# A change to a kernel

A Trainium2 kernel in raw Bass. Each change is traced through the code before it is run; then its result is given, and at the end why.

## The inputs

From the reference program:

~~~python
kernel_name = 'mk_seq_postln_d1_jaxref_r8_d40c00'
~~~

The reference program's inputs, by name, type and shape:

~~~text
L0_attn_x: float32 [4, 1024, 128]
L0_attn_W_dq: float32 [64, 128]
L0_attn_W_uq: float32 [128, 64]
L0_attn_W_dkv: float32 [64, 128]
L0_attn_W_uk: float32 [128, 64]
L0_attn_W_uv: float32 [128, 64]
L0_attn_W_o: float32 [128, 128]
L0_ffn_w_gate: float32 [352, 128]
L0_ffn_w_up: float32 [352, 128]
L0_ffn_w_down: float32 [128, 352]
~~~

## The kernel

This version passes the check below. Parts that the changes do not touch are left out, as marked.

~~~python
from contextlib import ExitStack
import concourse.bass as bass
from concourse import mybir
ALU = mybir.AluOpType
ACT = mybir.ActivationFunctionType
AX = mybir.AxisListType
F32 = mybir.dt.float32
BF16 = mybir.dt.bfloat16
U32 = mybir.dt.uint32
P = 128
HEADS = 16
QUADS = 4
PAIRS = 2
PARTS = 3
SLOTS = PARTS * PARTS
CHUNK = 512
# ... lines 17 to 24 stand in the diff
class Signal:
    def __init__(self, sem, per, by=1):
        self.sem, self.per, self.by = sem, per, by
    def at(self, b, k):
        return (b * self.per + k + 1) * self.by
def build(nc, x, w_dq, w_uq, w_dkv, w_uk, w_uv, w_o, w_gate, w_up, w_down, out):
    B, T, C = x.shape
    LAT = w_dkv.shape[0]
    FF = w_gate.shape[0]
    HS = C // HEADS
    NT = T // P
    NC = T // CHUNK
    PER = CHUNK // P
    FT = (FF + P - 1) // P
    FTAIL = FF - (FT - 1) * P
    FB = FF // BLOCK
    CB = C // BLOCK
# ... lines 42 to 64 stand in the diff
    with ExitStack() as ctx:
        def sb(name, shape, dt=F32):
            return ctx.enter_context(nc.sbuf_tensor(name, shape, dt))
        def ps(name, shape, dt=F32):
            return ctx.enter_context(nc.psum_tensor(name, shape, dt))
        def sig(name, per=1, by=1):
            return Signal(ctx.enter_context(nc.semaphore(name)), per, by)
        ring = [ps(f"ring{i}", [P, 2, CHUNK]) for i in range(3)]
# ... lines 73 to 76 left out
        ident16 = sb("ident16", [P, P], BF16)
        mask_q = sb("mask_q", [P, P], BF16)
        mask_k = sb("mask_k", [P, P], BF16)
# ... lines 80 to 96 left out
        probs = sb("probs", [P, P_RING, 2, CHUNK])
# ... lines 98 to 108 left out
        parts3 = [sb(f"part{n}", [P, 2, T], BF16) for n in range(PARTS)]
        rest = sb("rest", [P, 2, CHUNK])
        q_op = sb("q_op", [P, HEADS, T], BF16)
        k_op = sb("k_op", [P, HEADS, T], BF16)
        v_stage = sb("v_stage", [P, NT, HEADS, HS])
        v_op = sb("v_op", [P, NT, HEADS, 32])
        MX = 2 * PAIRS * NT
        top = sb("top", [P, NC, PAIRS, 2, NT])
# ... lines 117 to 125 left out
        mv = sb("mv", [P, NT, 2])
        rstd = sb("rstd", [P, NT])
        x1 = sb("x1", [P, NT, C])
# ... lines 129 to 143 left out
        h_wide = sb("h_wide", [P, 2, FB])
        h_inv = sb("h_inv", [P, 2, FB])
        h_t = sb("h_t", [P, NT, FT, P])
        z = sb("z", [P, 2, PER, C])
# ... lines 148 to 154 stand in the diff
        ones_in = sig("ones_in")
        prep_mm = sig("prep_mm")
        prep_cp = sig("prep_cp")
        wq_v = sig("wq_v")
        wq_p = sig("wq_p")
        scale_p = sig("scale_p")
        zeroed = sig("zeroed")
        xp_in = sig("xp_in", 1, 16)
# ... lines 163 to 181 stand in the diff
        g_mm, g_exp, g_cp, u_mm, gu_v = [sig(f"g_{n}", NT) for n in ("mm", "exp", "cp", "up", "gu")]
        d_p, s_v, h_p = [sig(f"h_{n}", NT) for n in ("one", "sig", "h")]
# ... lines 184 to 190 stand in the diff
                 "gate": g_cp, "up": gu_v, "ht": ht_cp, "down": z_v}
        block = ctx.enter_context(nc.Block())
        def tile_pos(b, a, s):
            u = a + s // STEPS
            return b + u // QUADS, u % QUADS, s % STEPS
        @block.sync
        def _(sp):
            for dst, src in ((s_dq, w_dq), (s_uq, w_uq), (s_dkv, w_dkv), (s_uk, w_uk), (s_uv, w_uv), (s_o, w_o)):
                sp.dma_start(dst[:, :], src).then_inc(wt_in.sem, 16)
            sp.dma_start(xp[:, :, :], x[0].rearrange("(n p) c -> p n c", p=P)).then_inc(xp_in.sem, 16)
            sp.dma_start(r[:, :, :], x[0].rearrange("(n p) c -> p n c", p=P)).then_inc(r_in.sem, 16)
            sp.wait_ge(zeroed.sem, 7)
            sp.dma_start(k_op[ROWS:ROWS + PARTS, :, :],
# ... lines 204 to 220 stand in the diff
                    sp.dma_start(q_op[ROWS + s:ROWS + s + 1, 4 * a:4 * (a + 1), :].rearrange("o h (n q) -> o (h n) q", q=P),
                                 top_t[MX * s:MX * (s + 1), :]).then_inc(mrow_in.sem, 16)
            for n in range(2):
                scratch_out(0, n)
            for a in range(QUADS):
                operands_in(0, a)
            max_rows_in(0, 0)
            for b in range(B):
                if b > 0:
                    operands_in(b, QUADS - 1)
                if b + 1 < B:
# ... lines 232 to 260 stand in the diff
                sp.wait_ge(stored[c].sem, stored[c].at(B - 1, 0))
        @block.tensor
        def _(pe):
            pe.wait_ge(wt_in.sem, 6 * 16)
            pe.wait_ge(consts.sem, 4)
            nc.tensor.transpose(misc[0:LAT, 0:C], s_uq[:, :], ident[:, :])
            nc.tensor.transpose(misc[:, C:2 * C], s_o[:, :], ident[:, :]).then_inc(prep_mm.sem, 1)
# ... lines 268 to 270 left out
            nc.tensor.matmul(misc[0:LAT, 2 * C:3 * C], s_uv[:, :], o_t[:, :], start=True, stop=True).then_inc(prep_mm.sem, 1)
            pe.wait_ge(prep_cp.sem, 2)
            nc.tensor.matmul(misc[0:LAT, 0:C], s_uk[:, :], aq_t[:, :], start=True, stop=True)
            nc.tensor.matmul(misc[:, C:2 * C], s_dkv[:, :], ve[:, :], start=True, stop=True).then_inc(prep_mm.sem, 1)
            pe.wait_ge(prep_cp.sem, 3)
            nc.tensor.matmul(misc[:, 0:C], s_dkv[:, :], ke_t[:, :], start=True, stop=True).then_inc(prep_mm.sem, 1)
            pe.wait_ge(prep_cp.sem, 4)
            prev = [None]
            def misc_job(kind, b, k):
# ... lines 280 to 282 left out
                if kind == "xt":
                    if k == 0:
                        pe.wait_ge(xp_in.sem, xp_in.at(b, 0))
                    for n in range(PER):
                        last = nc.tensor.transpose(misc[:, n * P:(n + 1) * P], xp[:, PER * k + n, :], ident[:, :])
                    last.then_inc(xt_mm.sem, 1)
# ... lines 289 to 293 left out
                elif kind == "v":
                    for n in range(PER):
                        last = nc.tensor.matmul(misc[:, n * P:(n + 1) * P], x_t[:, (PER * k + n) * P:(PER * k + n + 1) * P],
                                                bv[:, :], start=True, stop=True)
                    last.then_inc(v_mm.sem, 1)
                elif kind == "mt":
                    pe.wait_ge(m_3.sem, m_3.at(b, k))
                    nc.tensor.transpose(misc16[0:PARTS * MX, 0:P], top_parts[:, :, :].rearrange("q s m -> q (s m)"),
                                        ident16[:, :]).then_inc(mt_mm.sem, 1)
                elif kind == "yn":
                    pe.wait_ge(yt_cp.sem, yt_cp.at(b, k))
                    for n in range(PER):
                        last = nc.tensor.transpose(misc[:, n * P:(n + 1) * P], yt[:, k % 2, n * P:(n + 1) * P], ident[:, :])
                    last.then_inc(yn_mm.sem, 1)
                elif kind == "x1t":
                    pe.wait_ge(xq_p.sem, xq_p.at(b, 0))
                    for n in range(PER):
                        t = PER * k + n
                        last = nc.tensor.transpose(misc[:, n * P:(n + 1) * P],
                                                   xq[:, CB * t:CB * (t + 1), :].rearrange("p n k -> p (n k)"), ident[:, :])
                    last.then_inc(x1t_mm.sem, 1)
                elif kind in ("gate", "up"):
                    pe.wait_ge(x1t_cp.sem, x1t_cp.at(b, k // PER))
                    w, s = (wg_t, g_mm) if kind == "gate" else (wu_t, u_mm)
                    nc.tensor.matmul(misc[:, 0:FF], xq_t[:, k * P:(k + 1) * P], w[:, :], start=True, stop=True).then_inc(s.sem, 1)
                elif kind == "ht":
                    pe.wait_ge(hq_p.sem, hq_p.at(b, k))
                    hf = hx[:, k % 2, :, :].rearrange("p n k -> p (n k)")
                    for f in range(FT):
                        w = min(P, FF - f * P)
                        last = nc.tensor.transpose(misc[0:w, f * P:(f + 1) * P], hf[:, f * P:f * P + w], ident[:, :])
                    last.then_inc(ht_mm.sem, 1)
                elif kind == "down":
                    pe.wait_ge(ht_cp.sem, ht_cp.at(b, PER * (k + 1) - 1))
                    for n in range(PER):
                        for f in range(FT):
                            w = min(P, FF - f * P)
                            last = nc.tensor.matmul(misc[:, n * P:(n + 1) * P], h_t[0:w, PER * k + n, f, :], wd_t[0:w, f, :],
                                                    start=(f == 0), stop=(f == FT - 1))
                    last.then_inc(dn_mm.sem, 1)
# ... lines 334 to 382 stand in the diff
            for s in range(STEPS + LEAD):
                if s >= 3:
                    pe.wait_ge(s_max.sem, s - 2)
                score_max(0, s // STEPS, s % STEPS, s % 3)
                if s == STEPS - 1:
                    misc_job("mt", 0, 0)
# ... lines 389 to 404 left out
            for b in range(B + 1):
                for n in range(BODY):
                    if b < B:
                        a, s = n // STEPS, n % STEPS
                        nb, na, ns = tile_pos(b, a, s + STEPS + LEAD)
                        if nb < B:
                            if n < 2 and b == 0:
                                pe.wait_ge(s_max.sem, STEPS + LEAD)
                            else:
                                pn = b * BODY + n - 2
                                pe.wait_ge(t_exp.sem, pn + 1)
                            score_max(nb, na, ns, 2 * n % 3)
                        if nb < B:
                            pe.wait_ge(s_max.sem, b * BODY + n + STEPS + LEAD)
                        else:
# ... lines 420 to 430 stand in the diff
        @block.scalar
        def _(act):
            act.wait_ge(wq_p.sem, 1)
            for n, w in ((0, w_gate), (1, w_up)):
                whole = (FT - 1) * P
                dst = wn[:, CB * FT * n:CB * FT * (n + 1), :].rearrange("p (f n) k -> p f (n k)", f=FT)
                act.dma_start(dst[:, 0:FT - 1, :], w[0:whole].rearrange("(f p) c -> p f c", p=P)).then_inc(ffw_in.sem, 16)
                act.dma_start(dst[0:FTAIL, FT - 1, :], w[whole:FF]).then_inc(ffw_in.sem, 16)
            act.dma_start(wn[:, 2 * FT * CB:, :].rearrange("p n k -> p (n k)"), w_down).then_inc(ffw_in.sem, 16)
            def copies(*pairs):
                for dst, src in pairs:
                    last = nc.scalar.copy(dst, src)
                last.then_inc(prep_cp.sem, 1)
# ... lines 444 to 450 left out
            copies((bk[:, :], misc[:, 0:C]))
            def misc_read(kind, b, k):
                if kind == "xt":
                    act.wait_ge(xt_mm.sem, xt_mm.at(b, k))
                    if b > 0:
                        act.wait_ge(v_mm.sem, v_mm.at(b - 1, 1))
                    nc.scalar.copy(x_t[:, k * CHUNK:(k + 1) * CHUNK], misc[:, :]).then_inc(xt_cp.sem, 1)
                elif kind in "qk":
# ... lines 459 to 465 stand in the diff
                    if b > 0:
                        act.wait_ge(vop_p.sem, vop_p.at(b - 1, QUADS - 1))
                    nc.scalar.copy(v_stage[:, PER * k:PER * (k + 1), :, :].rearrange("p n h d -> p (n h d)"),
                                   misc[:, :]).then_inc(v_cp.sem, 1)
                elif kind == "mt":
                    act.wait_ge(mt_mm.sem, mt_mm.at(b, k))
                    if (b, k) != (0, 0):
                        act.wait_ge(mrow_in.sem, mrow_in.at(b, PARTS * k) - 16)
                    nc.scalar.copy(top_t[:, :], misc16[0:PARTS * MX, 0:P]).then_inc(mt_cp.sem, 1)
                elif kind == "x1t":
                    act.wait_ge(x1t_mm.sem, x1t_mm.at(b, k))
                    if b > 0:
                        act.wait_ge(u_mm.sem, u_mm.at(b - 1, NT - 1))
                    nc.scalar.copy(xq_t[:, k * CHUNK:(k + 1) * CHUNK], misc[:, :]).then_inc(x1t_cp.sem, 1)
# ... lines 480 to 486 left out
                elif kind == "ht":
                    act.wait_ge(ht_mm.sem, ht_mm.at(b, k))
                    if b > 0:
                        act.wait_ge(dn_mm.sem, dn_mm.at(b - 1, k // PER))
# ... lines 491 to 507 stand in the diff
            for kind, k in (("xt", 0), ("xt", 1), ("q", 0), ("q", 1), ("k", 0), ("k", 1), ("v", 0), ("v", 1), ("mt", 0)):
                misc_read(kind, 0, k)
            for n in range(2 * FT):
                f = n % FT
                w = min(P, FF - f * P)
                dst = wg_t if n < FT else wu_t
                act.wait_ge(prep_mm.sem, 5 + n)
                copies((dst[:, f * P:f * P + w], misc[:, 0:w]))
# ... lines 516 to 518 left out
                copies((wd_t[0:w, f, :], misc[0:w, 0:P]))
            for b in range(B + 1):
                for n in range(BODY):
# ... lines 522 to 528 stand in the diff
                            out_copy(b, NC * a - 1)
                        elif a == 0 and b > 0:
                            out_copy(b - 1, QUADS * NC - 1)
                    for kind, d, k in at_step[n]:
                        if 0 <= b + d < B and (b < B or d < 0):
                            misc_read(kind, b + d, k)
        @block.vector
        def _(dve):
            nc.vector.memset(top[:, :, :, :, :], MASKED)
            dve.wait_ge(ffw_in.sem, 5 * 16)
            dve.wait_ge(wq_p.sem, 1)
            nc.vector.tensor_reduce(w_amax[:, :], wn[:, :, :], AX.X, ALU.max, apply_absolute_value=True).then_inc(wq_v.sem, 1)
            def part_rest(b, n):
                dve.wait_ge(p1_cp.sem, p1_cp.at(b, n))
                if b * 4 + n >= 2:
                    dve.wait_ge(p3_p.sem, p3_p.at(b, n) - 2)
# ... lines 545 to 557 stand in the diff
                    dve.wait_ge(m_r2.sem, b * QUADS + a)
                nc.vector.tensor_tensor(top_all[:, :], top[:, 0, :, :, :].rearrange("q p e n -> q (p e n)"),
                                        top[:, 1, :, :, :].rearrange("q p e n -> q (p e n)"), ALU.max).then_inc(m_all.sem, 1)
            for n in range(4):
                part_rest(0, n)
            for s in range(STEPS + LEAD):
                maximum(0, s // STEPS, s % STEPS, s % 3)
# ... lines 565 to 572 left out
            nc.vector.tensor_scalar(w_b[:, :, :], w_b[:, :, :], 1.0, ROUND, ALU.max, ALU.mult).then_inc(wq_v.sem, 1)
            def output(b, k):
# ... lines 575 to 577 left out
                nc.vector.reciprocal(inv[:, :, :], y4[:, :, :, HS]).then_inc(yn_inv.sem, 1)
# ... lines 579 to 581 left out
                nc.vector.tensor_tensor(yq[:, :, :, :], y4[:, :, :, 0:HS],
                                        inv[:, :, :].unsqueeze(3).to_broadcast([P, PER, 4, HS]), ALU.mult).then_inc(yn_mul.sem, 1)
                dve.wait_ge(yn_mul.sem, yn_mul.at(b, k))
                dve.wait_ge(r_in.sem, r_in.at(b, 0))
                rr = r[:, PER * c:PER * (c + 1), 4 * HS * a:4 * HS * (a + 1)]
                nc.vector.tensor_tensor(rr, rr, yq[:, :, :, :].rearrange("p n h d -> p n (h d)"), ALU.add).then_inc(yn_add.sem, 1)
            def norm_stats(b):
                dve.wait_ge(yn_add.sem, yn_add.at(b, QUADS * NC - 1))
                for t in range(NT):
                    last = nc.vector.bn_stats(stats[:, t, :], r[:, t, :])
# ... lines 592 to 604 stand in the diff
                                            ALU.max, apply_absolute_value=True).then_inc(xa_v.sem, 1)
                elif stage == 1:
                    dve.wait_ge(xw_p.sem, xw_p.at(b, 0))
                    if b > 0:
                        dve.wait_ge(xd_p.sem, xd_p.at(b - 1, 0))
                    nc.vector.reciprocal(x_inv[:, :], x_wide[:, :]).then_inc(xi_v.sem, 1)
                else:
                    dve.wait_ge(xd_p.sem, xd_p.at(b, 0))
                    if b > 0:
                        dve.wait_ge(xr_p.sem, xr_p.at(b - 1, 0))
                    nc.vector.tensor_scalar(xc[:, :, :].bitcast(U32), xq[:, :, :].bitcast(U32), 0x7F800000, None,
                                            ALU.bitwise_and).then_inc(xe_v.sem, 1)
                    dve.wait_ge(xe_v.sem, xe_v.at(b, 0))
                    nc.vector.tensor_scalar(xc[:, :, :], xc[:, :, :], 1.0, ROUND, ALU.max, ALU.mult).then_inc(xc_v.sem, 1)
            def up_product(b, t):
# ... lines 620 to 623 left out
                nc.vector.tensor_tensor(gu[:, t % 2, :], misc[:, 0:FF], gs[:, t % 2, :], ALU.mult).then_inc(gu_v.sem, 1)
            def quant_h(b, t, stage):
# ... lines 626 to 641 left out
                elif stage == 3:
# ... lines 643 to 648 left out
                    nc.vector.tensor_scalar(hc[:, n, :, :], hc[:, n, :, :], 1.0, ROUND, ALU.max, ALU.mult).then_inc(hc_v.sem, 1)
            def second_norm(b, c):
                dve.wait_ge(dn_mm.sem, dn_mm.at(b, c))
                if b > 0:
                    dve.wait_ge(stored[c].sem, stored[c].at(b - 1, 0))
                nc.vector.tensor_tensor(z[:, c, :, :], misc[:, :].rearrange("p (n c) -> p n c", n=PER),
                                        x1[:, PER * c:PER * (c + 1), :], ALU.add).then_inc(z_v.sem, 1)
                dve.wait_ge(z_v.sem, z_v.at(b, c))
                for t in range(PER):
                    last = nc.vector.bn_stats(stats2[:, t, :], z[:, c, t, :])
# ... lines 659 to 665 stand in the diff
            for b in range(B + 1):
                for n in range(BODY):
                    a, s = n // STEPS, n % STEPS
                    if b < B:
                        nb, na, ns = tile_pos(b, a, s + STEPS + LEAD)
                        if nb < B:
# ... lines 672 to 674 left out
                    for kind, d, k in at_step[n]:
                        if 0 <= b + d < B and (b < B or d < 0):
                            if kind in ("q", "k"):
                                part_rest(b + d, k + (2 if kind == "k" else 0))
                            elif kind == "yn":
                                output(b + d, k)
                            elif kind == "up":
                                up_product(b + d, k)
                            elif kind == "down":
                                second_norm(b + d, k)
# ... lines 685 to 696 stand in the diff
            for dst, value in ((ident[:, :], 0.0), (mask_q[:, :], 0.0), (mask_k[:, :], 0.0),
                               (v_op[:, :, :, HS + 1:32], 0.0), (v_op[:, :, :, HS:HS + 1], 1.0),
                               (neg_half[:, :], -0.5), (ones_row[:, :], 1.0)):
                nc.gpsimd.memset(dst, value).then_inc(zeroed.sem, 1)
# ... lines 701 to 709 left out
            select(mask_q[:, :], [[-1, P]], ALU.is_ge, MASKED)
            select(mask_k[:, :], [[1, P]], ALU.is_ge, MASKED, sign=-1)
            pool.wait_ge(consts.sem, 3)
            nc.gpsimd.tensor_copy(ident16[:, :], ident[:, :]).then_inc(consts.sem, 1)
# ... lines 714 to 720 stand in the diff
                nc.gpsimd.tensor_tensor(p3, rest[:, n % 2, :], p2, ALU.subtract).then_inc(p3_p.sem, 1)
# ... lines 722 to 728 stand in the diff
                ps_ = [top_parts[:, s, :] for s in range(PARTS)]
                pool.wait_ge(m_all.sem, m_all.at(b, a))
                if b * QUADS + a > 0:
                    pool.wait_ge(mt_mm.sem, b * QUADS + a)
                nc.gpsimd.tensor_scalar(ps_[0], v, -1.0, None, ALU.mult).then_inc(m_1.sem, 1)
# ... lines 734 to 736 left out
                nc.gpsimd.tensor_scalar(ps_[1], t, -1.0, None, ALU.mult).then_inc(m_2.sem, 1)
# ... lines 738 to 740 left out
                nc.gpsimd.tensor_scalar(ps_[2], t, -1.0, None, ALU.mult).then_inc(m_3.sem, 1)
# ... lines 742 to 747 left out
            nc.gpsimd.tensor_scalar(w_scale[:, :], w_amax[:, :], 1.0 / 6.0, 1e-12, ALU.mult, ALU.max).then_inc(scale_p.sem, 1)
            pool.wait_ge(scale_p.sem, 1)
            nc.gpsimd.tensor_scalar(w_wide[:, :], w_scale[:, :], DOWN, None, ALU.mult).then_inc(wq_p.sem, 1)
            pool.wait_ge(wq_v.sem, 2)
            nc.gpsimd.tensor_tensor(w_a[:, :, :], wn[:, :, :], w_inv[:, :].unsqueeze(2).to_broadcast([P, WB, BLOCK]),
                                    ALU.mult).then_inc(wq_p.sem, 1)
# ... lines 754 to 756 left out
            nc.gpsimd.tensor_tensor(w_a[:, :, :], w_a[:, :, :], w_b[:, :, :], ALU.subtract).then_inc(scale_p.sem, 1)
            pool.wait_ge(scale_p.sem, 3)
            nc.gpsimd.tensor_tensor(w_a[:, :, :], w_a[:, :, :], w_scale[:, :].unsqueeze(2).to_broadcast([P, WB, BLOCK]),
                                    ALU.mult).then_inc(wq_p.sem, 1)
            def rstd_of(dst, var, n, ve, rs, b, k):
# ... lines 762 to 777 stand in the diff
                pool.wait_ge(s1.sem, s1.at(b, k))
                nc.gpsimd.tensor_scalar(wide, sc_, DOWN, None, ALU.mult).then_inc(s2.sem, 1)
            def rounded(dst, magic, sc_, ready, s1, s2, s3, b, k):
                pool.wait_ge(ready.sem, ready.at(b, k))
                nc.gpsimd.tensor_tensor(dst, dst, magic, ALU.add).then_inc(s1.sem, 1)
                pool.wait_ge(s1.sem, s1.at(b, k))
                nc.gpsimd.tensor_tensor(dst, dst, magic, ALU.subtract).then_inc(s2.sem, 1)
                pool.wait_ge(s2.sem, s2.at(b, k))
                nc.gpsimd.tensor_tensor(dst, dst, sc_, ALU.mult).then_inc(s3.sem, 1)
            def quant_x(b, stage):
                sh = [P, NT * CB, BLOCK]
                if stage == 0:
                    if b > 0:
                        pool.wait_ge(xi_v.sem, xi_v.at(b - 1, 0))
                    scales(x_amax[:, :], x_sc[:, :], x_wide[:, :], xa_v, xs_p, xw_p, b, 0)
                elif stage == 1:
                    pool.wait_ge(xi_v.sem, xi_v.at(b, 0))
                    if b > 0:
                        pool.wait_ge(x1t_mm.sem, x1t_mm.at(b - 1, 1))
                    nc.gpsimd.tensor_tensor(xq[:, :, :], x1[:, :, :].rearrange("p n (m k) -> p (n m) k", k=BLOCK),
                                            x_inv[:, :].unsqueeze(2).to_broadcast(sh), ALU.mult).then_inc(xd_p.sem, 1)
                else:
                    rounded(xq[:, :, :], xc[:, :, :], x_sc[:, :].unsqueeze(2).to_broadcast(sh), xc_v, xu_p, xr_p, xq_p, b, 0)
            def ffn(b, t, stage):
# ... lines 802 to 806 left out
                elif stage == 1:
                    pool.wait_ge(s_v.sem, s_v.at(b, t))
                    pool.wait_ge(gu_v.sem, gu_v.at(b, t))
                    nc.gpsimd.tensor_tensor(hn.rearrange("p n k -> p (n k)"), gu[:, n, :], eg[:, n, :], ALU.mult).then_inc(h_p.sem, 1)
# ... lines 811 to 814 left out
                elif stage == 3:
                    pool.wait_ge(hi_v.sem, hi_v.at(b, t))
                    if g >= 2:
                        pool.wait_ge(ht_mm.sem, g - 1)
# ... lines 819 to 831 stand in the diff
                    if s == 3:
                        if a == 0 and 0 < b < B:
                            values(b, QUADS - 1)
                        elif a > 0 and b + 1 < B:
                            values(b + 1, a - 1)
                    for kind, d, k in at_step[n]:
# ... lines 838 to 855 stand in the diff
        'L0_ffn_w_gate', 'L0_ffn_w_up', 'L0_ffn_w_down']
def kernel(**inputs):
    import numpy as _np
# ... lines 859 to 863 left out
    for name in _INS:
        a = _np.ascontiguousarray(inputs[name])
        arrays[f"in_{name}_dram"] = a
        args.append(nc.dram_tensor(f"in_{name}_dram", a.shape, _mybir.dt.from_np(a.dtype), kind="ExternalInput").ap())
    shape = arrays["in_L0_attn_x_dram"].shape
    args.append(nc.dram_tensor("out_0_dram", shape, _mybir.dt.float32, kind="ExternalOutput").ap())
# ... lines 870 to 872 left out
~~~

## The check

Each version is built for the chip and then run in the instruction-level simulator with its race detector on. The run must end, and the outputs must be finite and agree with the reference within bounds. A version can fail by a data race, a semaphore race, a deadlock, NaN or inf, wrong values, a read of memory that it has not written, or a refusal by the build. The simulator fills memory that was never written with NaN and refuses most reads of bytes that still belong to an earlier tile. The race detector takes semaphore waits and drains, with what follows from them, as order. Queue order serves between TensorE's matmuls and transposes, except in the row-tile case below; on another engine it does not order a compute instruction's write after an earlier compute instruction's read, whatever the distance. It also counts as data races, when nothing orders them, two engines on one PSUM bank and 32-partition quadrant, reads included; two matmuls from different row tiles of one tiling mode into one bank and quadrant; and two Pool instructions in which different Q7 cores both read or both write the same 16 partitions, the cores being counted from each operand's start partition. A wait on an engine's compute instruction covers its earlier compute instructions. Most reads of SBUF or PSUM bytes last written under another tensor's name are refused, padding included.

## Change 1, to the kernel above

~~~diff
--- before.py
+++ after.py
@@ -17,8 +17,8 @@
 BLOCK = 16
 EPS = 1e-5
 MASKED = -1e30
-LEAD = 9
-STEPS = 24
+LEAD = 6
+STEPS = 18
 P_RING = 6
 ROUND = 1.5 * 2.0 ** 22
 DOWN = 1.0 + 2.0 ** -22
@@ -42,23 +42,38 @@
     ROWS = SLOTS * HS
     SCALE = float(HS) ** -0.5
     BODY = QUADS * STEPS
-    S_LIST = [(i, kc, p) for i in range(NT) for kc in range(i // PER + 1) for p in range(PAIRS)]
-    T_LIST = [(c, j, p) for c in range(NC) for j in range(PER * (c + 1)) for p in range(PAIRS)]
-    Q_PART = [s // PARTS for s in range(SLOTS)]
-    K_PART = [s % PARTS for s in range(SLOTS)]
+    S_LIST = [[(i, kc, p, at, n) for i, kc, at, n in tile] for p in range(PAIRS) for tile in (
+        [(3, 0, 0, 4 * P)], [(0, 0, 0, P), (2, 0, P, 3 * P)], [(1, 0, 0, 2 * P), (5, 1, 2 * P, 2 * P)],
+        [(4, 0, 0, 4 * P)], [(5, 0, 0, 4 * P)], [(6, 0, 0, 4 * P)], [(7, 0, 0, 4 * P)],
+        [(4, 1, 0, P), (6, 1, P, 3 * P)], [(7, 1, 0, 4 * P)])]
+    T_LIST = []
+    for c in range(NC):
+        first = PER * c
+        T_LIST += [[(c, j, p, 0, 4 * P)] for j in range(first + 1) for p in range(PAIRS)]
+        T_LIST += [[(c, first + 1, p, 0, 3 * P), (c, first + 3, p, 3 * P, P)] for p in range(PAIRS)]
+        T_LIST += [[(c, first + 2, p, 2 * P * p, 2 * P) for p in range(PAIRS)]]
+    W_LIST = []
+    for c in range(NC):
+        for j in [*range(PER * c + 2), PER * c + 3, PER * c + 2]:
+            where = {p: (t, at) for t, tile in enumerate(T_LIST) for cc, jj, p, at, n in tile if (cc, jj) == (c, j)}
+            W_LIST.append((max(t for t, _ in where.values()), c, j, where))
+    W_LIST.sort(key=lambda w: w[0])
+    WS = len(W_LIST)
+    FREED = [max(n + 1 for n, w in enumerate(W_LIST) if t in [x for x, _ in w[3].values()]) for t in range(STEPS)]
+    LAST_W = [max(n for n, w in enumerate(W_LIST) if w[1] == c) for c in range(NC)]
     assert len(S_LIST) == STEPS and len(T_LIST) == STEPS
-    jobs = [(4, "yn", -1, QUADS * NC - 1)]
+    jobs = [(3, "yn", -1, QUADS * NC - 1)]
     for a in range(QUADS):
-        jobs.append((STEPS * a + 13, "yn", 0, NC * a))
+        jobs.append((STEPS * a + 9, "yn", 0, NC * a))
         if a < QUADS - 1:
-            jobs.append((STEPS * a + 28, "yn", 0, NC * a + 1))
-    jobs += [(STEPS * a + 17, "mt", (a + 1) // QUADS, (a + 1) % QUADS) for a in range(QUADS)]
-    jobs += [(6, "xt", 1, 0), (7, "xt", 1, 1), (9, "q", 1, 0), (10, "q", 1, 1), (11, "k", 1, 0),
-             (12, "k", 1, 1), (15, "v", 1, 0), (16, "v", 1, 1)]
-    jobs += [(19, "x1t", -1, 0), (20, "x1t", -1, 1)]
+            jobs.append((STEPS * a + 21, "yn", 0, NC * a + 1))
+    jobs += [(STEPS * a + 14, "mt", (a + 1) // QUADS, (a + 1) % QUADS) for a in range(QUADS)]
+    jobs += [(2, "xt", 1, 0), (4, "xt", 1, 1), (5, "q", 1, 0), (7, "q", 1, 1), (8, "k", 1, 0),
+             (10, "k", 1, 1), (11, "v", 1, 0), (12, "v", 1, 1)]
+    jobs += [(13, "x1t", -1, 0), (14, "x1t", -1, 1)]
     for t in range(NT):
-        jobs += [(21 + 8 * t, "gate", -1, t), (22 + 8 * t, "up", -1, t), (32 + 8 * t, "ht", -1, t)]
-    jobs += [(61, "down", -1, 0), (92, "down", -1, 1)]
+        jobs += [(15 + 6 * t, "gate", -1, t), (16 + 6 * t, "up", -1, t), (24 + 6 * t, "ht", -1, t)]
+    jobs += [(45, "down", -1, 0), (69, "down", -1, 1)]
     order = {k: n for n, k in enumerate(["yn", "mt", "xt", "q", "k", "v", "x1t", "down", "ht", "up", "gate"])}
     jobs.sort(key=lambda j: (j[0], order[j[1]]))
     at_step = [[(kind, d, k) for s, kind, d, k in jobs if s == n] for n in range(BODY)]
@@ -148,7 +163,7 @@
         stats2 = sb("stats2", [P, PER, 6])
         mv2 = sb("mv2", [P, PER, 2])
         rstd2 = sb("rstd2", [P, PER])
-        scratch = {w: nc.dram_tensor(f"scratch_{w}", [B, C, SLOTS, T], BF16, kind="Internal").ap() for w in "qk"}
+        scratch = {w: nc.dram_tensor(f"scratch_{w}", [B, C, PARTS, T], BF16, kind="Internal").ap() for w in "qk"}
         wt_in = sig("wt_in")
         ffw_in = sig("ffw_in")
         consts = sig("consts")
@@ -163,19 +178,19 @@
         r_in = sig("r_in", 1, 16)
         xt_mm, xt_cp = sig("xt_mm", 2), sig("xt_cp", 2)
         qk_mm, p1_cp, r1_v, p2_p, p3_p = sig("qk_mm", 4), sig("p1_cp", 4), sig("r1_v", 4), sig("p2_p", 4), sig("p3_p", 4)
-        scr = [sig(f"scr_{n}", SLOTS, 16) for n in "qk"]
-        op_in = [sig(f"op_in{a}", 2, 16) for a in range(QUADS)]
+        scr = [sig(f"scr_{n}", PARTS, 16) for n in "qk"]
+        op_in = [sig(f"op_in{a}", PARTS + SLOTS, 16) for a in range(QUADS)]
         v_mm, v_cp, vop_p = sig("v_mm", 2), sig("v_cp", 2), sig("vop_p", QUADS)
         s_mm, s_max = sig("s_mm", BODY), sig("s_max", BODY)
         m_all, m_1, m_r1, m_2, m_r2, m_3 = [sig(f"m_{n}", QUADS) for n in ("all", "1", "r1", "2", "r2", "3")]
         mt_mm, mt_cp = sig("mt_mm", QUADS), sig("mt_cp", QUADS)
         mrow_in = sig("mrow_in", QUADS * PARTS, 16)
         t_mm, t_exp = sig("t_mm", BODY), sig("t_exp", BODY)
-        av_mm = sig("av_mm", BODY // 2)
+        av_mm = sig("av_mm", QUADS * WS)
         yt_cp = sig("yt_cp", QUADS * NC)
         yn_mm, yn_inv, yn_mul, yn_add = [sig(f"yn_{n}", QUADS * NC) for n in ("mm", "inv", "mul", "add")]
         ln_st, ln_mv, ln_ve, ln_rs = sig("ln_st", 1), sig("ln_mv", 1), sig("ln_ve", 1), sig("ln_rs", 1)
-        x1_p = sig("x1_p", 1)
+        x1_v = sig("x1_v", 1)
         xa_v, xs_p, xw_p, xi_v, xd_p, xe_v, xc_v, xu_p, xr_p, xq_p = [
             sig(f"x_{n}", 1) for n in ("amax", "scale", "wide", "inv", "div", "exp", "magic", "up", "round", "quant")]
         x1t_mm, x1t_cp = sig("x1t_mm", 2), sig("x1t_cp", 2)
@@ -184,7 +199,7 @@
         ha_v, hs_p, hw_p, hi_v, hd_p, he_v, hc_v, hu_p, hr_p, hq_p = [
             sig(f"hq_{n}", NT) for n in ("amax", "scale", "wide", "inv", "div", "exp", "magic", "up", "round", "quant")]
         ht_mm, ht_cp = sig("ht_mm", NT), sig("ht_cp", NT)
-        dn_mm, z_v, z_st, z_mv, z_ve, z_rs, fin_p = [
+        dn_mm, z_v, z_st, z_mv, z_ve, z_rs, fin_v = [
             sig(f"dn_{n}", 2) for n in ("mm", "z", "stats", "mv", "ve", "rstd", "fin")]
         stored = [sig(f"stored{c}", 1, 16) for c in range(2)]
         frees = {"yn": yn_mul, "mt": mt_cp, "xt": xt_cp, "q": r1_v, "k": r1_v, "v": v_cp, "x1t": x1t_cp,
@@ -204,17 +219,22 @@
                          ones_row[:, :].unsqueeze(1).to_broadcast([PARTS, HEADS, T])).then_inc(ones_in.sem, 16)
             def scratch_out(b, n):
                 sp.wait_ge(p3_p.sem, p3_p.at(b, 2 * n + 1))
-                for slot, part in enumerate((Q_PART, K_PART)[n]):
-                    sp.dma_start(scratch["qk"[n]][b, :, slot], parts3[part][:, n, :]).then_inc(scr[n].sem, 16)
+                for part in range(PARTS):
+                    sp.dma_start(scratch["qk"[n]][b, :, part], parts3[part][:, n, :]).then_inc(scr[n].sem, 16)
             def operands_in(b, a):
                 if a == 0:
                     for s in scr:
-                        sp.wait_ge(s.sem, s.at(b, SLOTS - 1))
+                        sp.wait_ge(s.sem, s.at(b, PARTS - 1))
                 if b > 0:
                     sp.wait_ge(t_mm.sem, t_mm.at(b - 1, STEPS * (a + 1) - 1))
-                for which, dst in (("q", q_op), ("k", k_op)):
-                    sp.dma_start(dst[0:ROWS, 4 * a:4 * (a + 1), :],
-                                 scratch[which][b, 4 * HS * a:4 * HS * (a + 1)].rearrange("(h d) s t -> (d s) h t", d=HS)).then_inc(op_in[a].sem, 16)
+                rows = HS * PARTS
+                q, k = [scratch[w][b, 4 * HS * a:4 * HS * (a + 1)].rearrange("(h d) s t -> d s h t", d=HS) for w in "qk"]
+                for i in range(PARTS):
+                    sp.dma_start(k_op[rows * i:rows * (i + 1), 4 * a:4 * (a + 1), :],
+                                 k.rearrange("d s h t -> (d s) h t")).then_inc(op_in[a].sem, 16)
+                    for j in range(PARTS):
+                        sp.dma_start(q_op[rows * i + j:rows * (i + 1):PARTS, 4 * a:4 * (a + 1), :],
+                                     q[:, i]).then_inc(op_in[a].sem, 16)
             def max_rows_in(b, a):
                 sp.wait_ge(mt_cp.sem, mt_cp.at(b, a))
                 for s in range(PARTS):
@@ -232,29 +252,28 @@
                     sp.wait_ge(xt_mm.sem, xt_mm.at(b, 1))
                     sp.dma_start(xp[:, :, :], x[b + 1].rearrange("(n p) c -> p n c", p=P)).then_inc(xp_in.sem, 16)
                 if b > 0:
-                    sp.wait_ge(x1_p.sem, x1_p.at(b - 1, 0))
+                    sp.wait_ge(x1_v.sem, x1_v.at(b - 1, 0))
                     sp.dma_start(r[:, :, :], x[b].rearrange("(n p) c -> p n c", p=P)).then_inc(r_in.sem, 16)
+                max_rows_in(b, 1)
                 if b + 1 < B:
                     for n in range(2):
                         scratch_out(b + 1, n)
-                max_rows_in(b, 1)
-                if b + 1 < B:
                     operands_in(b + 1, 0)
                 max_rows_in(b, 2)
                 if b + 1 < B:
                     operands_in(b + 1, 1)
                 if b > 0:
-                    sp.wait_ge(fin_p.sem, fin_p.at(b - 1, 0))
+                    sp.wait_ge(fin_v.sem, fin_v.at(b - 1, 0))
                     sp.dma_start(out[b - 1, 0:CHUNK].rearrange("(n p) c -> p n c", p=P), z[:, 0, :, :]).then_inc(stored[0].sem, 16)
                 max_rows_in(b, 3)
                 if b + 1 < B:
                     operands_in(b + 1, 2)
                     max_rows_in(b + 1, 0)
                 if b > 0:
-                    sp.wait_ge(fin_p.sem, fin_p.at(b - 1, 1))
+                    sp.wait_ge(fin_v.sem, fin_v.at(b - 1, 1))
                     sp.dma_start(out[b - 1, CHUNK:T].rearrange("(n p) c -> p n c", p=P), z[:, 1, :, :]).then_inc(stored[1].sem, 16)
             for c in range(2):
-                sp.wait_ge(fin_p.sem, fin_p.at(B - 1, c))
+                sp.wait_ge(fin_v.sem, fin_v.at(B - 1, c))
                 sp.dma_start(out[B - 1, c * CHUNK:(c + 1) * CHUNK].rearrange("(n p) c -> p n c", p=P),
                              z[:, c, :, :]).then_inc(stored[c].sem, 16)
             for c in range(2):
@@ -334,49 +353,47 @@
                 index = k + (2 if kind == "k" else 0)
                 prev[0] = (frees[kind], b, index)
             def score_max(b, a, s, slot):
-                i, kc, p = S_LIST[s]
                 if s == 0:
-                    pe.wait_ge(op_in[a].sem, op_in[a].at(b, 1))
-                n = min(CHUNK, P * (i + 1) - CHUNK * kc)
-                diag = kc == i // PER
+                    pe.wait_ge(op_in[a].sem, op_in[a].at(b, PARTS + SLOTS - 1))
                 for e in range(2):
-                    head = 4 * a + 2 * p + e
-                    last = nc.tensor.matmul(ring[slot][:, e, 0:n], q_op[0:ROWS, head, i * P:(i + 1) * P],
-                                            k_op[0:ROWS, head, kc * CHUNK:kc * CHUNK + n], start=True, stop=not diag)
-                    if diag:
-                        last = nc.tensor.matmul(ring[slot][:, e, n - P:n], ident16[:, :], mask_q[:, :],
-                                                start=False, stop=True)
+                    for i, kc, p, at, n in S_LIST[s]:
+                        head = 4 * a + 2 * p + e
+                        diag = kc == i // PER
+                        last = nc.tensor.matmul(ring[slot][:, e, at:at + n], q_op[0:ROWS, head, i * P:(i + 1) * P],
+                                                k_op[0:ROWS, head, kc * CHUNK:kc * CHUNK + n], start=True, stop=not diag)
+                        if diag:
+                            last = nc.tensor.matmul(ring[slot][:, e, at + n - P:at + n], ident16[:, :], mask_q[:, :],
+                                                    start=False, stop=True)
                 last.then_inc(s_mm.sem, 1)
             def score_probs(b, a, s, slot):
-                c, j, p = T_LIST[s]
                 if s == 0:
                     pe.wait_ge(mrow_in.sem, mrow_in.at(b, PARTS * (a + 1) - 1))
                     pe.wait_ge(ones_in.sem, 16)
-                lo = max(0, P * j - CHUNK * c)
-                n = CHUNK - lo
-                diag = j >= PER * c
                 rows = ROWS + PARTS
                 for e in range(2):
-                    head = 4 * a + 2 * p + e
-                    last = nc.tensor.matmul(ring[slot][:, e, 0:n], k_op[0:rows, head, j * P:(j + 1) * P],
-                                            q_op[0:rows, head, c * CHUNK + lo:(c + 1) * CHUNK], start=True, stop=not diag)
-                    if diag:
-                        last = nc.tensor.matmul(ring[slot][:, e, 0:P], ident16[:, :], mask_k[:, :], start=False, stop=True)
+                    for c, j, p, at, n in T_LIST[s]:
+                        head = 4 * a + 2 * p + e
+                        diag = j >= PER * c
+                        last = nc.tensor.matmul(ring[slot][:, e, at:at + n], k_op[0:rows, head, j * P:(j + 1) * P],
+                                                q_op[0:rows, head, (c + 1) * CHUNK - n:(c + 1) * CHUNK],
+                                                start=True, stop=not diag)
+                        if diag:
+                            last = nc.tensor.matmul(ring[slot][:, e, at:at + P], ident16[:, :], mask_k[:, :],
+                                                    start=False, stop=True)
                 last.then_inc(t_mm.sem, 1)
-            def weigh(b, a, s):
-                c, j, p = T_LIST[s]
-                n = STEPS * a + s
-                if s == 1:
+            def weigh(b, a, w):
+                t, c, j, where = W_LIST[w]
+                if w == 0:
                     pe.wait_ge(vop_p.sem, vop_p.at(b, a))
                 if j == 0 and (b, a, c) != (0, 0, 0):
-                    k = NC * a + c
-                    pe.wait_ge(yt_cp.sem, yt_cp.at(b, k) - 1)
-                pe.wait_ge(t_exp.sem, t_exp.at(b, n))
+                    pe.wait_ge(yt_cp.sem, yt_cp.at(b, NC * a + c) - 1)
+                pe.wait_ge(t_exp.sem, t_exp.at(b, STEPS * a + t))
                 lo = max(0, P * j - CHUNK * c)
                 for q in range(4):
+                    tile, at = where[q // 2]
                     last = nc.tensor.matmul(yt_ps[32 * q:32 * (q + 1), lo:CHUNK], v_op[:, j, 4 * a + q, :],
-                                            probs[:, (n - 1 + q // 2) % P_RING, q % 2, 0:CHUNK - lo],
-                                            start=(j == 0), stop=(j == PER * (c + 1) - 1))
+                                            probs[:, (STEPS * a + tile) % P_RING, q % 2, at:at + CHUNK - lo],
+                                            start=(j == 0), stop=(w in LAST_W))
                 last.then_inc(av_mm.sem, 1)
             for kind, k in (("xt", 0), ("xt", 1), ("q", 0), ("q", 1), ("k", 0), ("k", 1), ("v", 0), ("v", 1)):
                 misc_job(kind, 0, k)
@@ -420,11 +437,13 @@
                             pe.wait_ge(s_max.sem, B * BODY)
                             pe.wait_ge(t_exp.sem, b * BODY + n - 2)
                         score_probs(b, a, s, (2 * n + 1) % 3)
-                    m = n - 2
-                    if n % 2 == 1 and m > 0 and b < B:
-                        weigh(b, m // STEPS, m % STEPS)
-                    elif n % 2 == 1 and m < 0 and b > 0:
-                        weigh(b - 1, QUADS - 1, STEPS + m)
+                    for w, (t, _, _, _) in enumerate(W_LIST):
+                        if n % STEPS == (t + 2) % STEPS:
+                            g = n - t - 2
+                            if g >= 0 and b < B:
+                                weigh(b, g // STEPS, w)
+                            elif g < 0 and b > 0:
+                                weigh(b - 1, QUADS - 1, w)
                     for kind, d, k in at_step[n]:
                         if 0 <= b + d < B and (b < B or d < 0):
                             misc_job(kind, b + d, k)
@@ -459,7 +478,7 @@
                     n = k + (2 if kind == "k" else 0)
                     act.wait_ge(qk_mm.sem, qk_mm.at(b, n))
                     if b > 0:
-                        act.wait_ge(scr[n // 2].sem, scr[n // 2].at(b - 1, SLOTS - 1))
+                        act.wait_ge(scr[n // 2].sem, scr[n // 2].at(b - 1, PARTS - 1))
                     nc.scalar.copy(parts3[0][:, n // 2, k * CHUNK:(k + 1) * CHUNK], misc[:, :]).then_inc(p1_cp.sem, 1)
                 elif kind == "v":
                     act.wait_ge(v_mm.sem, v_mm.at(b, k))
@@ -491,17 +510,15 @@
                     nc.scalar.copy(h_t[:, k, 0:FT - 1, :].rearrange("p f t -> p (f t)"), misc[:, 0:(FT - 1) * P])
                     nc.scalar.copy(h_t[0:FTAIL, k, FT - 1, :], misc[0:FTAIL, (FT - 1) * P:FT * P]).then_inc(ht_cp.sem, 1)
             def exps(b, a, s):
-                c, j, p = T_LIST[s]
                 n = STEPS * a + s
-                lo = max(0, P * j - CHUNK * c)
                 act.wait_ge(t_mm.sem, t_mm.at(b, n))
-                g = b * BODY + n
-                if g >= P_RING:
-                    act.wait_ge(av_mm.sem, (g - P_RING) // 2 + 1)
-                nc.scalar.activation(probs[:, n % P_RING, :, 0:CHUNK - lo], ring[(2 * n + 1) % 3][:, :, 0:CHUNK - lo],
+                g = b * BODY + n - P_RING
+                if g >= 0:
+                    act.wait_ge(av_mm.sem, g // STEPS * WS + FREED[g % STEPS])
+                nc.scalar.activation(probs[:, n % P_RING, :, :], ring[(2 * n + 1) % 3][:, :, :],
                                      ACT.Exp, scale=SCALE).then_inc(t_exp.sem, 1)
             def out_copy(b, k):
-                act.wait_ge(av_mm.sem, av_mm.at(b, (k // NC) * STEPS // 2 + (3 if k % NC == 0 else 11)))
+                act.wait_ge(av_mm.sem, av_mm.at(b, k // NC * WS + LAST_W[k % NC]))
                 if b * QUADS * NC + k >= 2:
                     act.wait_ge(yn_mm.sem, yn_mm.at(b, k) - 2)
                 nc.scalar.copy(yt[:, k % 2, :], yt_ps[:, :]).then_inc(yt_cp.sem, 1)
@@ -522,7 +539,7 @@
                     a, s = n // STEPS, n % STEPS
                     if b < B:
                         exps(b, a, s)
-                    if s == 10 and b < B:
+                    if s == 7 and b < B:
                         out_copy(b, NC * a)
                     if s == 2:
                         if a > 0 and b < B:
@@ -545,13 +562,13 @@
                 nc.vector.tensor_tensor(rest[:, n % 2, :], misc[:, :],
                                         parts3[0][:, n // 2, n % 2 * CHUNK:(n % 2 + 1) * CHUNK], ALU.subtract).then_inc(r1_v.sem, 1)
             def maximum(b, a, s, slot):
-                i, kc, p = S_LIST[s]
-                n = min(CHUNK, P * (i + 1) - CHUNK * kc)
                 g = b * BODY + STEPS * a + s
                 dve.wait_ge(s_mm.sem, g + 1)
                 if s == 0 and g > 0:
                     dve.wait_ge(m_all.sem, b * QUADS + a)
-                nc.vector.tensor_reduce(top[:, kc, p, :, i], ring[slot][:, :, 0:n], AX.X, ALU.max).then_inc(s_max.sem, 1)
+                for i, kc, p, at, n in S_LIST[s]:
+                    last = nc.vector.tensor_reduce(top[:, kc, p, :, i], ring[slot][:, :, at:at + n], AX.X, ALU.max)
+                last.then_inc(s_max.sem, 1)
             def combine(b, a):
                 dve.wait_ge(s_max.sem, b * BODY + STEPS * (a + 1))
                 if b * QUADS + a > 0:
@@ -592,13 +609,28 @@
                 last.then_inc(ln_st.sem, 1)
                 dve.wait_ge(ln_st.sem, ln_st.at(b, 0))
                 if b > 0:
-                    dve.wait_ge(x1_p.sem, x1_p.at(b - 1, 0))
+                    dve.wait_ge(x1_v.sem, x1_v.at(b - 1, 0))
                 for t in range(NT):
                     last = nc.vector.bn_aggr(mv[:, t, :], stats[:, t, :])
                 last.then_inc(ln_mv.sem, 1)
+            def first_norm(b):
+                dve.wait_ge(ln_rs.sem, ln_rs.at(b, 0))
+                if b > 0:
+                    dve.wait_ge(xd_p.sem, xd_p.at(b - 1, 0))
+                    dve.wait_ge(z_v.sem, z_v.at(b - 1, 1))
+                for t in range(NT):
+                    last = nc.vector.tensor_scalar(x1[:, t, :], r[:, t, :], mv[:, t, 0:1], rstd[:, t:t + 1],
+                                                   ALU.subtract, ALU.mult)
+                last.then_inc(x1_v.sem, 1)
+            def last_norm(b, c):
+                dve.wait_ge(z_rs.sem, z_rs.at(b, c))
+                for t in range(PER):
+                    last = nc.vector.tensor_scalar(z[:, c, t, :], z[:, c, t, :], mv2[:, t, 0:1], rstd2[:, t:t + 1],
+                                                   ALU.subtract, ALU.mult)
+                last.then_inc(fin_v.sem, 1)
             def quant_x(b, stage):
                 if stage == 0:
-                    dve.wait_ge(x1_p.sem, x1_p.at(b, 0))
+                    dve.wait_ge(x1_v.sem, x1_v.at(b, 0))
                     if b > 0:
                         dve.wait_ge(xs_p.sem, xs_p.at(b - 1, 0))
                     nc.vector.tensor_reduce(x_amax[:, :], x1[:, :, :].rearrange("p n (m k) -> p (n m) k", k=BLOCK), AX.X,
@@ -659,7 +691,7 @@
                 last.then_inc(z_st.sem, 1)
                 dve.wait_ge(z_st.sem, z_st.at(b, c))
                 if b * 2 + c > 0:
-                    dve.wait_ge(fin_p.sem, b * 2 + c)
+                    dve.wait_ge(fin_v.sem, b * 2 + c)
                 for t in range(PER):
                     last = nc.vector.bn_aggr(mv2[:, t, :], stats2[:, t, :])
                 last.then_inc(z_mv.sem, 1)
@@ -685,12 +717,16 @@
                     if b > 0:
                         if n == 4:
                             norm_stats(b - 1)
-                        if n in (9, 11, 14):
-                            quant_x(b - 1, (9, 11, 14).index(n))
-                        for stage, at in enumerate((23, 25, 27, 29)):
-                            t, m = divmod(n - at, 8)
+                        if n == 5:
+                            first_norm(b - 1)
+                        if n in (5, 7, 9):
+                            quant_x(b - 1, (5, 7, 9).index(n))
+                        for stage, at in enumerate((18, 20, 21, 22)):
+                            t, m = divmod(n - at, 6)
                             if m == 0 and 0 <= t < NT:
                                 quant_h(b - 1, t, stage)
+                        if n in (46, 70):
+                            last_norm(b - 1, (46, 70).index(n))
         @block.gpsimd
         def _(pool):
             nc.gpsimd.memset(wn[:, :, :], 0.0).then_inc(wq_p.sem, 1)
@@ -714,7 +750,7 @@
             def parts(b, n):
                 pool.wait_ge(r1_v.sem, r1_v.at(b, n))
                 if b > 0:
-                    pool.wait_ge(scr[n // 2].sem, scr[n // 2].at(b - 1, SLOTS - 1))
+                    pool.wait_ge(scr[n // 2].sem, scr[n // 2].at(b - 1, PARTS - 1))
                 p2, p3 = [t[:, n // 2, n % 2 * CHUNK:(n % 2 + 1) * CHUNK] for t in parts3[1:]]
                 nc.gpsimd.tensor_copy(p2, rest[:, n % 2, :]).then_inc(p2_p.sem, 1)
                 pool.wait_ge(p2_p.sem, p2_p.at(b, n))
@@ -722,7 +758,7 @@
             def values(b, a):
                 pool.wait_ge(v_cp.sem, v_cp.at(b, 1))
                 if b > 0:
-                    pool.wait_ge(av_mm.sem, av_mm.at(b - 1, STEPS // 2 * (a + 1) - 1))
+                    pool.wait_ge(av_mm.sem, av_mm.at(b - 1, WS * (a + 1) - 1))
                 nc.gpsimd.tensor_copy(v_op[:, :, 4 * a:4 * (a + 1), 0:HS], v_stage[:, :, 4 * a:4 * (a + 1), :]).then_inc(vop_p.sem, 1)
             def top_split(b, a):
                 v, t = top_all[:, :], top_rest[:, :]
@@ -762,16 +798,6 @@
                 nc.gpsimd.tensor_scalar(dst, var, EPS, None, ALU.add).then_inc(ve.sem, 1)
                 pool.wait_ge(ve.sem, ve.at(b, k))
                 nc.gpsimd.tensor_tensor(dst, dst, neg_half[:, 0:n], ALU.pow).then_inc(rs.sem, 1)
-                pool.wait_ge(rs.sem, rs.at(b, k))
-            def first_norm(b):
-                pool.wait_ge(ln_mv.sem, ln_mv.at(b, 0))
-                rstd_of(rstd[:, :], mv[:, :, 1], NT, ln_ve, ln_rs, b, 0)
-                if b > 0:
-                    pool.wait_ge(z_v.sem, z_v.at(b - 1, 1))
-                for t in range(NT):
-                    last = nc.gpsimd.tensor_scalar(x1[:, t, :], r[:, t, :], mv[:, t, 0:1], rstd[:, t:t + 1],
-                                                   ALU.subtract, ALU.mult)
-                last.then_inc(x1_p.sem, 1)
             def scales(amax, sc_, wide, ready, s1, s2, b, k):
                 pool.wait_ge(ready.sem, ready.at(b, k))
                 nc.gpsimd.tensor_scalar(sc_, amax, 1.0 / 6.0, 1e-12, ALU.mult, ALU.max).then_inc(s1.sem, 1)
@@ -819,13 +845,6 @@
                     nc.gpsimd.tensor_tensor(hxn, hn, h_inv[:, n, :].unsqueeze(2).to_broadcast(sh), ALU.mult).then_inc(hd_p.sem, 1)
                 else:
                     rounded(hxn, hc[:, n, :, :], h_sc[:, n, :].unsqueeze(2).to_broadcast(sh), hc_v, hu_p, hr_p, hq_p, b, t)
-            def last_norm(b, c):
-                pool.wait_ge(z_mv.sem, z_mv.at(b, c))
-                rstd_of(rstd2[:, :], mv2[:, :, 1], PER, z_ve, z_rs, b, c)
-                for t in range(PER):
-                    last = nc.gpsimd.tensor_scalar(z[:, c, t, :], z[:, c, t, :], mv2[:, t, 0:1], rstd2[:, t:t + 1],
-                                                   ALU.subtract, ALU.mult)
-                last.then_inc(fin_p.sem, 1)
             for b in range(B + 1):
                 for n in range(BODY):
                     a, s = n // STEPS, n % STEPS
@@ -838,18 +857,20 @@
                         if kind in ("q", "k") and b + 1 < B:
                             parts(b + 1, k + (2 if kind == "k" else 0))
                         if kind == "down" and b > 0:
-                            last_norm(b - 1, k)
+                            pool.wait_ge(z_mv.sem, z_mv.at(b - 1, k))
+                            rstd_of(rstd2[:, :], mv2[:, :, 1], PER, z_ve, z_rs, b - 1, k)
                     if b < B:
                         nb, na, ns = tile_pos(b, a, s + STEPS + LEAD)
                         if nb < B and ns == STEPS - 1:
                             top_split(nb, na)
                     if b > 0:
                         if n == 4:
-                            first_norm(b - 1)
-                        if n in (9, 11, 14):
-                            quant_x(b - 1, (9, 11, 14).index(n))
-                        for stage, at in enumerate((22, 24, 26, 28, 30)):
-                            t, m = divmod(n - at, 8)
+                            pool.wait_ge(ln_mv.sem, ln_mv.at(b - 1, 0))
+                            rstd_of(rstd[:, :], mv[:, :, 1], NT, ln_ve, ln_rs, b - 1, 0)
+                        if n in (6, 7, 9):
+                            quant_x(b - 1, (6, 7, 9).index(n))
+                        for stage, at in enumerate((16, 19, 20, 21, 22)):
+                            t, m = divmod(n - at, 6)
                             if m == 0 and 0 <= t < NT:
                                 ffn(b - 1, t, stage)
 _INS = ['L0_attn_x', 'L0_attn_W_dq', 'L0_attn_W_uq', 'L0_attn_W_dkv', 'L0_attn_W_uk', 'L0_attn_W_uv', 'L0_attn_W_o',
~~~

### Trace

1. Hunks in order.
- Constants: LEAD 6, STEPS 18.
- S_LIST and T_LIST become lists of packed tiles. W_LIST, WS, FREED and LAST_W are new, and the job steps move.
- `scratch` holds PARTS rows. `scr` counts 3 and `op_in` 12 per batch, `av_mm` counts QUADS*WS, and x1_p and fin_p become x1_v and fin_v.
- SP: operand DMAs are rebuilt, and `max_rows_in(b, 1)` moves earlier.
- PE: `score_max`, `score_probs` and `weigh` change (ring, yt_ps, probs).
- ACT: `exps` and `out_copy` waits change.
- DVE: `maximum` loops, and it gains `first_norm` and `last_norm`.
- Pool: loses both norms, keeps `rstd_of`, and stage steps move.

2. S_LIST. Here T=1024, so NT=8, NC=2, PER=4; C=128, HS=8, ROWS=72. There are nine tiles for each of 2 pairs, so 18, and the assert holds. Each tile's widths sum to 512: 128+384, 256+256, 128+384. All twelve (i, kc) pairs appear, with n = 128(i+1)-512kc on diagonals. The `top` elements written are therefore the earlier ones, and the remainder keeps MASKED.

3. T_LIST. c=0 gives t0,t1 (j0), t2,t3 (j1 with j3), t4 (j2, both pairs). c=1 gives t5..t14 (j0..j4), t15,t16 (j5 with j7), t17 (j6). That is 18. The query slice starts at (c+1)*512-n: for j1 n=384 starts at 128, for j3 n=128 at 384. The mask goes to `at:at + P`, the diagonal block.

4. Do two groups in one bank spoil each other? The Trainium skill's PSUM page says a first matmul clears bits, not data, over the bank. In `score_max` and `score_probs`, each group finishes, mask matmul included, before the next `start=True`. Nothing later accumulates onto the first group, so its data stands.

5. W_LIST, sorted by last tile: w0 (t1,j0), w1,w2 (t3,j1,j3), w3 (t4,j2), w4 (t6), w5 (t8), w6 (t10), w7 (t12), w8 (t14), w9,w10 (t16,j5,j7), w11 (t17,j6). WS=12 and LAST_W=[3,11]. j0 is first in each chunk and starts all 512 columns, so j3 before j2 only changes the order of sums. FREED is 1,1,3,3,4,5,5,6,6,7,7,8,8,9,9,11,11,12.

6. Weigh trips use `n % STEPS == (t + 2) % STEPS`. n=3 gives w0 with g=0; n=5 gives w1,w2; n=18 gives w9,w10 with g=0; n=19 gives w11. In the next batch n=0 and n=1 give g=-18, so `weigh(b - 1, QUADS - 1, w)`. At b=B only these two steps run. The semaphore order matches the w index.

7. Can `probs` be overwritten early? 18 and 72 are multiples of 6, so `(STEPS * a + tile) % P_RING` equals the writer's slot. exp 11 reuses tile 5's slot and waits for av_mm ≥ 5, which is w4 at PE step 8. exp 21 reuses tile 15's slot and waits for 11, at PE step 18. In general the weigh falls by step n-3 and needs exps no later than n-5, so there is no cycle. `exps` reads all 512 columns, and every T tile fills 512.

8. Ring slots. The prologue's 24 tiles use s%3. n=0 puts a maximum in slot 0 and probs in slot 1; n=1 uses 2 and 0. Probs at n=1 waits for s_max ≥ 25, tile 24's reduction in slot 0. n=2 writes slot 1 after t_exp ≥ 1. In the tail, probs n waits for t_exp ≥ n-2, covering exp n-3 of the same slot. 144 is a multiple of 3, so batches join cleanly.

9. yt_ps. `out_copy` at s==7 waits for w3 (PE step 6), and w4 at step 8 waits for that copy. The second copy, at the next s==2, waits for w11 (step 1); w0 at step 3 waits for it. yn jobs at 9, 21 and 3 follow these copies.

10. Operand layout. k rows are 24i+3d+s from part s. `q_op[rows * i + j:rows * (i + 1):PARTS]` has ceil((24-j)/3)=8 rows, at 24i+3d+j, from q part i. Every (i,j) product appears once, as before, and rows 0..71 are all written. Is a partition step of 3 legal? The one-row step in the skill's SBUF page is for compute engines; the DMA page takes the partition from dim 0, which is where this step sits. The k source d and s steps, 3T and T, merge into 24 rows. DMAs number 3+9=12, matching `PARTS + SLOTS - 1`, a full count.

11. SP order for iteration b: `max_rows_in(b, 1)` (PE step 14), then scratch_out(b+1) (k job at step 10), then operands_in(b+1,0) after t_mm 17; score_max first needs it at n=48. Quad 1 waits for t_mm 35 and is needed at 66. Quad 2 waits for 53 and is needed at 84. Quad 3 follows t_mm 71 and is needed at 102. fin_v(b-1,0) comes at DVE step 46, before the mt job at 50 and rows needed at 54. mrow(b+1,0) precedes the fin_v wait of step 70. No cycle. Each row write follows its quad's operands_in wait, so old q_op readers are finished.

12. top_split falls where (s+6)%18 is 17, s=11, and mt is at 14. values(b,3) at n=3 waits for w11 of step 1. values(b+1,0) at 21 follows the v jobs at 11 and 12. Job steps reach at most 69, below 72.

13. first_norm. DVE step 4 gives ln_mv, Pool step 4 gives ln_rs, DVE step 5 waits for it and thereby for mv and rstd. Overwriting x1 needs its old readers: `xd_p` covers Pool and, through xi_v, the DVE amax read; `z_v.at(b - 1, 1)` covers the residual adds. mv and stats are guarded by x1_v and the ln_rs chain. The removed Pool wait on rs guarded only the removed norm. Next, Pool rewrites rstd after ln_mv, issued after DVE waited for x1_v.

14. quant_x: DVE5 amax, Pool6 scale, DVE7 reciprocal, Pool7 divide, DVE9, Pool9, then x1t at 13. Parts jobs at Pool 5 and 7 need only DVE part_rest, issued before that step's quant. SP loads r after x1_v of step 5, before yn's r_in wait at 9. It closes.

15. last_norm. down at 45, z_mv, Pool rstd_of at 45, DVE 46 waits for z_rs. bn_stats reads of z are ordered through z_st, z_mv and z_rs. second_norm(b,1) at 69 needs fin_v of the first half, issued at 46, so DVE does not wait on itself. Both [P,1] scalars are fp32.

16. FFN. Pool 16,19,20,21,22 and DVE 18,20,21,22, each +6t, form the alternating chain p0,d0,p1,d1,p2,d2,p3,d3,p4, then ht at 24. The new order up(1) before quant_h(0,3) at step 22 differs; up needs the gate copy of step 21 and its own matmul. The waits at lines 620-623 and 802-806 are left out, so buffer guards there rest unseen. The Pool order itself, s0 of t+1 before s4 of t, is that of the old table too. ht(3)=42 precedes down 45; ht(7)=66 precedes 69. At n=45 yn, down and gate share misc in one sorted order, each freed by a DVE or ACT instruction that needs no later PE job.

17. Weighing. No fault was met. The riskiest new access is the reuse of packed `probs` tiles read by two weighs, closed by `act.wait_ge(av_mm.sem, g // STEPS * WS + FREED[g % STEPS])`. Next is the interleaved q_op DMA, whose rows are disjoint and counted in full. Some doubt remains over the unseen FFN guards and over how the builder takes the stepped partition slice. The forecast is a pass.

Verdict before the run: it passes the check (chance of passing: 83 in 100).

### Result

The version passed the check.

## Why change 1 passed

A near version failed with a data race:

~~~text
RaceCondition: Single-core race (core 0)
READ(v_op) without proper synchronization with prior op WRITE(v_op) which is Pool instruction #54, but this READ is only synchronized with Pool instructions through #53.
Prior Instruction I-8946 :  PL TensorCopy wait:S[av_mm]>=9 out=[dt.float32@v_op_set:[[4096, 128], [512, 8], [32, 4], [1, 8]]] in=[dt.float32@v_stage_set:[[1024, 128], [128, 8], [1, 32]]]  update:S[vop_p]++1
[cut]
~~~

From that version to this one:

~~~diff
--- before.py
+++ after.py
@@ -759,5 +759,5 @@
                 pool.wait_ge(v_cp.sem, v_cp.at(b, 1))
                 if b > 0:
-                    pool.wait_ge(av_mm.sem, av_mm.at(b - 1, STEPS // 2 * (a + 1) - 1))
+                    pool.wait_ge(av_mm.sem, av_mm.at(b - 1, WS * (a + 1) - 1))
                 nc.gpsimd.tensor_copy(v_op[:, :, 4 * a:4 * (a + 1), 0:HS], v_stage[:, :, 4 * a:4 * (a + 1), :]).then_inc(vop_p.sem, 1)
             def top_split(b, a):
~~~

The easiest place to break was the batch-to-batch reuse of `v_op`. The change moves `av_mm` from one increment per two tiles to one per `W_LIST` entry. There are 12 per quad (`WS`), while `STEPS // 2` is now 9. Before the next batch overwrites four heads, `values` must wait for all 12.

`pool.wait_ge(av_mm.sem, av_mm.at(b - 1, WS * (a + 1) - 1))` does so: for b=1, a=0 it waits for 12.

The near version kept `STEPS // 2 * (a + 1) - 1`, index 8, and its message prints `wait:S[av_mm]>=9` on the `v_op` TensorCopy. Only b=1, a=0 gives that value. Nine increments cover w0 to w8. The entries w9, w10 and w11 (j=5, 7, 6) of quad 0 still read the old values in those heads. The message does not name the reading instruction. It is likely one of those three entries' matmuls, which have no wait on the new copy.

The deciding rule comes from the code and the message: the wait must reach the count of the last reader. Old values replaced early would give wrong sums on a chip too (not run).

The trace in hindsight. The forecast was right. Step 5 counted WS=12 and LAST_W=[3,11], and step 12 applied the count to `v_op`: "values(b,3) at n=3 waits for w11". For `values(b+1,0)` step 12 cited only the v jobs. Its `av_mm` wait comes from the same formula and gives 12, so the risk closes, though the trace named `probs` as the riskiest reuse instead.



Step 16 rested partly on left-out lines in `up_product` and `ffn`, as it said. The pass settles for the checker both doubts left in step 17: the FFN guards and the stepped `q_op` partition slice. It does not settle either for the chip.

To carry over. When a change alters how many increments a semaphore gets per quad, recompute every wait on it, including one on another engine that guards a buffer's reuse in the next batch, and check that it reaches the last reader.
